# A change to a kernel

A Trainium2 kernel in Tile. Each change is traced through the code before it is run; then its result is given, and at the end why.

## The inputs

The reference program's inputs, by name, type and shape:

~~~text
x: float32 [625, 1024]
src: int32 [20000]
dst: int32 [20000]
edge_type_2: int32 [20000]
L0_gnn_ln_weight: float32 [1024]
L0_gnn_W_rel: float32 [2, 1024, 286]
L0_gnn_W_root: float32 [1024, 286]
L0_gnn_conv_bias: float32 [286]
L0_gnn_wo_weight: float32 [286, 1024]
L0_ffn_rW: float32 [1024, 8]
L0_ffn_rb: float32 [8]
L0_ffn_W1: float32 [8, 1024, 256]
L0_ffn_b1: float32 [8, 256]
L0_ffn_W2: float32 [8, 256, 1024]
L0_ffn_b2: float32 [8, 1024]
L0_ffn_sW1: float32 [2, 1024, 256]
L0_ffn_sb1: float32 [2, 256]
L0_ffn_sW2: float32 [2, 256, 1024]
L0_ffn_sb2: float32 [2, 1024]
~~~

## The kernel

This version passes the check below. Parts that the changes do not touch are left out, as marked.

~~~python
from contextlib import ExitStack
import concourse.bass as bass
import concourse.tile as tile
from concourse import mybir
from concourse._compat import with_exitstack
from concourse.masks import make_identity
F32 = mybir.dt.float32
F16 = mybir.dt.float16
BF16 = mybir.dt.bfloat16
F32R = mybir.dt.float32r
I32 = mybir.dt.int32
I16 = mybir.dt.int16
AF = mybir.ActivationFunctionType
ALU = mybir.AluOpType
AX = mybir.AxisListType
N = 625
D = 1024
E = 20000
R = 2
F = 286
H = 256
NE = 8
NS = 2
TP = 125
NT = N // TP
KD = D // 128
EP = 125
EC = E // EP
WD = 63
DB = 2
SH = 313
PACK = 4096
ROUND = 1.5 * 2.0**23
DEG = E // N
SLACK = 384
LOW = [max(0, (EP * c - SLACK) // DEG) for c in range(EC)]
SPAN = (EP - 1 + 2 * SLACK) // DEG + 2
GROUPS = (4,) * 4 + (8,) * 18
assert sum(GROUPS) == EC and LOW[-1] + SPAN >= N
QC = 32
NJ = 11
NH2 = 3
NM2 = NH2 + 1
NQ = NJ - NM2
YB = 1024
HS = 64
QS = 32
NM = 5
FK = 96
NFK = 3
HK = H // 128
LN_EPS = 1e-5
T5_EPS = 1e-6
# ... lines 54 to 77 left out
):
    nc = tc.nc
    const = ctx.enter_context(tc.tile_pool(name="const", bufs=1))
    big = ctx.enter_context(tc.tile_pool(name="big", bufs=1))
    small = ctx.enter_context(tc.tile_pool(name="small", bufs=3))
    rows = ctx.enter_context(tc.tile_pool(name="rows", bufs=3))
    wts = ctx.enter_context(tc.tile_pool(name="wts", bufs=2))
    psum = ctx.enter_context(tc.tile_pool(name="psum", bufs=1, space=bass.MemoryType.PSUM))
    def ps_acc(name):
        return psum.tile([128, 512], F32, tag="acc", name=name, bufs=5)
    def ps_mm(name):
        return psum.tile([128, 512], F32, tag="mm", name=name, bufs=3)
    def bcast_rows(v, parts):
        return bass.AP(tensor=v.tensor, offset=v.offset, ap=[[0, parts], [1, v.shape[0]]])
    src_i = const.tile([EP, EC], I32, name="src_i")
    dst_i = const.tile([EP, EC], I32, name="dst_i")
    ety_i = const.tile([EP, EC], I32, name="ety_i")
# ... lines 95 to 97 left out
    xh = big.tile([TP, NT, D], F32, name="xh")
    for t in range(NT):
        nc.sync.dma_start(xh[:, t, :], x[t * TP : (t + 1) * TP, :])
    NV = KD + (NS + NE) * HK
    vec = const.tile([NV, 128], F32, name="vec")
# ... lines 103 to 105 left out
    cb = const.tile([TP, F], F32, name="cb")
    nc.scalar.dma_start(cb, bcast_rows(conv_bias, TP))
    rb_t = const.tile([TP, NE], F32, name="rb_t")
    nc.scalar.dma_start(rb_t, bcast_rows(rb, TP))
    b2x = const.tile([NS + NE, D], F32, name="b2x")
    nc.scalar.dma_start(b2x[:NS], sb2)
    nc.scalar.dma_start(b2x[NS:], b2)
    rw_t = const.tile([128, KD, NE], F32, name="rw_t")
    nc.scalar.dma_start(rw_t, rW.rearrange("(k p) e -> p k e", p=128))
    gnn = ExitStack()
    gbig = gnn.enter_context(tc.tile_pool(name="gbig", bufs=1))
    oneh = gnn.enter_context(tc.tile_pool(name="oneh", bufs=5))
    grow = gnn.enter_context(tc.tile_pool(name="grow", bufs=2))
    wg = gbig.tile([128, KD, R + 1, F], F32, name="wg")
# ... lines 120 to 122 left out
    wo_t = gbig.tile([FK, NFK, D], F32, name="wo_t")
    FL = F - 2 * FK
# ... lines 125 to 128 left out
    def load_expert(i):
        w1 = wts.tile([128, KD, H], F32, tag="w1", name=f"w1_{i}")
        w2 = wts.tile([128, HK, D], F32, tag="w2", name=f"w2_{i}")
        nc.sync.dma_start(w1, experts[i][0].rearrange("(k p) h -> p k h", p=128))
        nc.sync.dma_start(w2, experts[i][1].rearrange("(k p) d -> p k d", p=128))
        loaded[i] = (w1, w2)
    KEYS = R * N
    iota = const.tile([128, KEYS], F16, name="iota")
    nc.gpsimd.iota(iota, pattern=[[1, KEYS]], base=0, channel_multiplier=0,
                   allow_small_or_imprecise_dtypes=True)
    ident = const.tile([128, 128], F32, name="ident")
    make_identity(nc, ident)
    lower = const.tile([TP, NE, NE], F32, name="lower")
# ... lines 142 to 144 left out
    srcf = const.tile([EP, EC], F32, name="srcf")
    nc.vector.tensor_copy(srcf, src_i)
    key = const.tile([EP, EC], F32, name="key")
    nc.vector.scalar_tensor_tensor(key, ety_i, float(N), dst_i, op0=ALU.mult, op1=ALU.add)
    def rsqrt(v, scale, eps, name):
        c = small.tile([TP, 4], F32, tag="rsq", name=name)
        nc.vector.tensor_scalar(c[:, 0:1], v, scale, eps, op0=ALU.mult, op1=ALU.add)
        nc.scalar.activation(c[:, 1:2], c[:, 0:1], AF.Sqrt)
        nc.vector.reciprocal(c[:, 2:3], c[:, 1:2])
        nc.vector.scalar_tensor_tensor(c[:, 3:4], c[:, 2:3], c[:, 0:1], c[:, 2:3],
                                       op0=ALU.mult, op1=ALU.mult)
        nc.vector.tensor_scalar(c[:, 3:4], c[:, 3:4], -0.5, 1.5, op0=ALU.mult, op1=ALU.add)
        r = small.tile([TP, 1], F32, tag="rsqo", name=name + "o")
        nc.vector.tensor_mul(r, c[:, 2:3], c[:, 3:4])
        return r
    def layernorm(row, h, name):
        st = small.tile([TP, 2, 6], F32, tag="st", name=name + "s")
        for s in range(2):
            nc.vector.bn_stats(st[:, s, :], row[:, s * 512 : (s + 1) * 512])
        mv = small.tile([TP, 2], F32, tag="mv", name=name + "m")
        nc.vector.bn_aggr(mv, st.rearrange("p a b -> p (a b)"))
        rstd = rsqrt(mv[:, 1:2], 1.0, LN_EPS, name + "r")
        nc.vector.tensor_scalar(h, row, mv[:, 0:1], rstd, op0=ALU.subtract, op1=ALU.mult)
    vT = const.tile([128, NV], F32, name="vT")
    def transpose_vec():
        p = ps_mm("p_vec")
        nc.tensor.transpose(p[:, :NV], vec, ident[:NV, :NV])
        nc.vector.tensor_copy(vT, p[:, :NV])
    hns = {}
    def norms(t):
        h = rows.tile([TP, D], F32, tag="h", name=f"h_{t}")
        layernorm(xh[:, t, :], h, f"ln1_{t}")
        hn = grow.tile([TP, D], F32, tag="hn", name=f"hn_{t}", bufs=1)
        ss = small.tile([TP, 1], F32, tag="ss", name=f"ss_{t}")
        nc.scalar.activation(hn, h, AF.Square, accum_out=ss)
        r2 = rsqrt(ss, 1.0 / D, T5_EPS, f"t5_{t}")
        nc.scalar.activation(hn, h, AF.Copy, scale=r2)
        nc.vector.tensor_add(xh[:, t, :], xh[:, t, :], h)
        hns[t] = hn
    nT = big.tile([128, KD, N], F32, tag="actT", name="nT")
# ... lines 185 to 197 left out
    CT = gbig.tile([128, NM, KEYS], F32, name="CT")
    PASSES = [(0, 418), (418, 418), (836, KEYS - 836)]
    def count_pass(i, between):
        c0, cn = PASSES[i]
        accs = [ps_acc(f"cnt_{i}_{m}") for m in range(NM)]
        for c in range(EC):
            oh_s = oneh.tile([EP, NM * 128], F16, tag="oh_s", name=f"ohs_{i}_{c}")
            nc.vector.tensor_scalar(oh_s, iota[:EP, : NM * 128], srcf[:, c : c + 1], None,
                                    op0=ALU.is_equal)
            oh_k = oneh.tile([EP, 418], F16, tag="oh_k", name=f"ohk_{i}_{c}")
# ... lines 208 to 218 left out
    P = gbig.tile([128, NM, R, F + 1], F32, name="P")
    nc.gpsimd.memset(P[:, :, :, F : F + 1], 1.0)
    agg = gbig.tile([TP, NT, F], F32, name="agg")
    rows_of = [min(128, N - 128 * m) for m in range(NM)]
    def project():
        for m in range(NM):
            n = rows_of[m]
            for r in range(R):
                p = ps_mm(f"p_rel_{m}_{r}")
                for k in range(KD):
                    nc.tensor.matmul(p[:n, :F], nT[:, k, m * 128 : m * 128 + n], wg[:, k, r, :],
                                     start=(k == 0), stop=(k == KD - 1))
                nc.scalar.copy(P[:n, m, r, :F], p[:n, :F])
        for d in range(NT):
            p = ps_mm(f"p_root_{d}")
            for k in range(KD):
                nc.tensor.matmul(p[:TP, :F], nT[:, k, d * TP : (d + 1) * TP], wg[:, k, R, :],
                                 start=(k == 0), stop=(k == KD - 1))
            nc.vector.tensor_add(agg[:, d, :], p[:TP, :F], cb)
    def aggregate(d, r):
        p = ps_mm(f"p_agg_{d}_{r}")
        at = r * N + d * TP
        for m in range(NM):
            n = rows_of[m]
            nc.tensor.matmul(p[:TP, : F + 1], CT[:n, m, at : at + TP], P[:n, m, r, :],
                             start=(m == 0), stop=(m == NM - 1))
        inv = small.tile([TP, 2], F32, tag="inv", name=f"inv_{d}_{r}")
        nc.vector.tensor_scalar(inv[:, 0:1], p[:TP, F : F + 1], 1.0, None, op0=ALU.max)
        nc.vector.reciprocal(inv[:, 1:2], inv[:, 0:1])
        nc.vector.scalar_tensor_tensor(agg[:, d, :], p[:TP, :F], inv[:, 1:2], agg[:, d, :],
                                       op0=ALU.mult, op1=ALU.add)
    els = {}
    def elu(d):
        z = agg[:, d, :]
        lo = grow.tile([TP, F], F32, tag="lo", name=f"lo_{d}")
        nc.vector.tensor_scalar(lo, z, 0.0, None, op0=ALU.min)
        nc.scalar.activation(lo, lo, AF.Exp)
        el = grow.tile([TP, NFK * FK], F32, tag="el", name=f"el_{d}", bufs=3)
        nc.vector.memset(el[:, F:], 0.0)
        nc.vector.tensor_scalar(el[:, :F], z, 0.0, None, op0=ALU.max)
        nc.vector.scalar_tensor_tensor(el[:, :F], lo, -1.0, el[:, :F], op0=ALU.add, op1=ALU.add)
        els[d] = el
    h2s = {}
    def output_proj(d):
# ... lines 263 to 266 left out
        eT = grow.tile([FK, NFK, TP], F32, tag="eT", name=f"eT_{d}")
        nc.scalar.copy(eT, pv)
        for s in range(2):
            cols = slice(s * 512, (s + 1) * 512)
            p = ps_acc(f"p_y_{d}_{s}")
            for k in range(NFK):
                n = FK if k < NFK - 1 else FL
                nc.tensor.matmul(p[:TP, :], eT[:n, k, :], wo_t[:n, k, cols],
                                 start=(k == 0), stop=(k == NFK - 1))
            nc.vector.tensor_add(xh[:, d, cols], xh[:, d, cols], p[:TP, :])
        h2 = rows.tile([TP, D], F32, tag="h", name=f"h2_{d}")
        layernorm(xh[:, d, :], h2, f"ln2_{d}")
        h2s[d] = h2
    def between0(c):
        t, at = divmod(c, EC // NT)
        if at == 8:
            norms(t)
        if at == 24:
            if t == 0:
                transpose_vec()
            to_columns(t, hns[t], nT, True)
# ... lines 288 to 293 left out
    h2T = big.tile([128, KD, N], F32, tag="actT", name="h2T")
    gates = const.tile([TP, NT, NE], F32, name="gates")
    def gate(d):
        p = ps_mm(f"p_gate_{d}")
        for k in range(KD):
            nc.tensor.matmul(p[:TP, :NE], h2T[:, k, d * TP : (d + 1) * TP], rw_t[:, k, :],
                             start=(k == 0), stop=(k == KD - 1))
        nc.vector.tensor_add(gates[:, d, :], p[:TP, :NE], rb_t)
# ... lines 302 to 310 left out
    hid = ctx.enter_context(tc.tile_pool(name="hid", bufs=2))
    for d in range(NT):
        gate(d)
    w = const.tile([TP, NT, NS + NE], F32, name="w")
    wT = const.tile([NS + NE, N], F32, name="wT")
    def route():
# ... lines 317 to 319 left out
        above = const.tile(full, F32, name="above")
        equal = const.tile(full, F32, name="equal")
# ... lines 322 to 325 left out
        sel = const.tile([TP, NT, NE], F32, name="sel")
        nc.vector.tensor_reduce(sel, above, axis=AX.X, op=ALU.add)
        nc.vector.tensor_scalar(sel, sel, 1.5, None, op0=ALU.is_lt)
        top = const.tile([TP, NT], F32, name="top")
        nc.vector.tensor_reduce(top, gates, axis=AX.X, op=ALU.max)
        ex = const.tile([TP, NT, NE], F32, name="ex")
# ... lines 332 to 335 left out
        tot = const.tile([TP, NT], F32, name="tot")
        nc.vector.tensor_reduce(tot, ex, axis=AX.X, op=ALU.add)
        inv = const.tile([TP, NT], F32, name="tot_inv")
        nc.vector.reciprocal(inv, tot)
        nc.vector.memset(w[:, :, :NS], 1.0 / NS)
        nc.vector.tensor_mul(w[:, :, NS:], ex, inv[:, :, None].to_broadcast(wide))
    def output_biases():
# ... lines 343 to 348 left out
        for d in range(NT):
            for s in range(2):
                cols = slice(s * 512, (s + 1) * 512)
                p = ps_acc(f"p_b2_{d}_{s}")
                nc.tensor.matmul(p[:TP, :], wT[:, d * TP : (d + 1) * TP], b2x[:, cols],
                                 start=True, stop=True)
                nc.vector.tensor_add(xh[:, d, cols], xh[:, d, cols], p[:TP, :])
    hTs = {}
    CUTS = ((0, 313), (313, N))
    def expert_in(i):
        w1, _ = loaded[i]
        hT = hid.tile([128, HK, N], F32, tag="hT", name=f"hT_{i}")
        for t in range(HK):
            b = KD + i * HK + t
            for a, z in CUTS:
                p = ps_mm(f"p_h_{i}_{t}_{a}")
                for k in range(KD):
                    nc.tensor.matmul(p[:, : z - a], w1[:, k, t * 128 : (t + 1) * 128],
                                     h2T[:, k, a:z], start=(k == 0), stop=(k == KD - 1))
                nc.scalar.activation(hT[:, t, a:z], p[:, : z - a], AF.Gelu, bias=vT[:, b : b + 1])
        hTs[i] = hT
    def expert_out(i, store):
        _, w2 = loaded[i]
        for d in range(NT):
            for s in range(2):
                cols = slice(s * 512, (s + 1) * 512)
                p = ps_acc(f"p_o_{i}_{d}_{s}")
                for k in range(HK):
                    nc.tensor.matmul(p[:TP, :], hTs[i][:, k, d * TP : (d + 1) * TP], w2[:, k, cols],
                                     start=(k == 0), stop=(k == HK - 1))
                nc.vector.scalar_tensor_tensor(xh[:, d, cols], p[:TP, :], w[:, d, i : i + 1],
                                               xh[:, d, cols], op0=ALU.mult, op1=ALU.add)
                if store:
                    nc.gpsimd.dma_start(out[d * TP : (d + 1) * TP, cols], xh[:, d, cols])
    for i in range(len(experts)):
        load_expert(i)
# ... lines 385 to 393 left out
def sparse_kernel(
    ctx: ExitStack,
    tc: tile.TileContext,
    flag,
# ... lines 398 to 417 left out
):
    nc = tc.nc
    def pool(stack, name, bufs=1, side="left", **kw):
        return stack.enter_context(tc.tile_pool(name=name, bufs=bufs, side=side,
                                                reuse_waits="tile", **kw))
    const = pool(ctx, "const")
    small = pool(ctx, "small", 3)
    banks_of = ExitStack()
    psum, nacc = [banks_of.enter_context(tc.tile_pool(name="psum", bufs=1, space=bass.MemoryType.PSUM))], [3]
    dram = ctx.enter_context(tc.tile_pool(name="dram", bufs=1, space=bass.MemoryType.DRAM))
    h2d = dram.tile([N, D], F32, name="h2d")
    x1d = dram.tile([N, D], F32, name="x1d")
    yt = dram.tile([2 * YB, D], F32, name="yt")
    def ps_acc(name):
        return psum[0].tile([128, 512], F32, tag="acc", name=name, bufs=nacc[0])
    def ps_mm(name):
        return psum[0].tile([128, 512], F32, tag="mm", name=name, bufs=3)
    def bcast_rows(v, parts):
        return bass.AP(tensor=v.tensor, offset=v.offset, ap=[[0, parts], [1, v.shape[0]]])
    gnn = ExitStack()
    gbig = pool(gnn, "gbig")
    gsum = pool(gnn, "gsum")
    rows = pool(gnn, "rows", NT)
    grow = pool(gnn, "grow", 2)
    cnts = ExitStack()
    cbig = pool(cnts, "cbig")
    crow = pool(cnts, "crow", 2)
    front = ExitStack()
    fbig = pool(front, "fbig", side="right")
    oneh = pool(front, "oneh", 5, side="right")
    PARTS = (slice(0, 112), slice(112, TP))
    hot = fbig.tile([128, 128], BF16, name="hot")
    nil = fbig.tile([1, 512], BF16, name="nil")
    nc.vector.memset(nil, 0.0)
    nc.vector.memset(hot, 1.0)
    EH = EC // 2
    rows_i = {}
    for name, v, eng in (("ety", edge_type, nc.sync), ("dst", dst, nc.scalar), ("src", src, nc.sync)):
        ti = (crow.tile([EH, 2 * EP], I32, tag="rest", name=f"{name}_i") if v is not src
              else grow.tile([EH, 2 * EP], I32, tag="lo", name=f"{name}_i"))
        eng.dma_start(ti, v.rearrange("(c p) -> c p", p=2 * EP))
        rows_i[name] = ti
    NV = KD + (NS + NE) * HK
    vec = fbig.tile([NV, 128], F32, name="vec")
    lnw = fbig.tile([KD, 128], F32, name="lnw")
    nc.scalar.dma_start(lnw, ln_w.rearrange("(k p) -> k p", p=128))
    xh = gsum.tile([128, NT, D], F32, name="xh")
    wg = fbig.tile([128, KD, R + 1, F], F32, name="wg")
    def load_x(t, n):
        nc.sync.dma_start(xh[:, t : t + n, :], bass.AP(tensor=x.tensor, offset=x.offset + t * TP * D,
                                                       ap=[[D, 128], [TP * D, n], [1, D]]))
    def load_w(r, w, *ks):
        for k in ks or (slice(0, KD),):
            nc.sync.dma_start(wg[:, k, r, :], w.rearrange("(k p) f -> p k f", p=128)[:, k])
# ... lines 472 to 476 left out
    for r in PARTS:
        nc.sync.dma_start(xh[r, NT - 1, :], x[(NT - 1) * TP + r.start : (NT - 1) * TP + r.stop, :])
    load_w(1, W_rel[1])
    load_w(R, W_root)
    low = fbig.tile([EH, 2, 2], F32, name="low")
    nc.gpsimd.iota(low[:, 0], pattern=[[EP, 2]], base=-SLACK, channel_multiplier=2 * EP,
                   allow_small_or_imprecise_dtypes=True)
    ident = const.tile([128, 128], F32, name="ident")
    make_identity(nc, ident)
    iota = fbig.tile([128, 128], F16, name="iota")
    nc.gpsimd.iota(iota, pattern=[[1, 128]], base=0, channel_multiplier=0,
                   allow_small_or_imprecise_dtypes=True)
    KR = 2 * SPAN
    onec = const.tile([128, 1], F32, name="onec")
    sixteenth = const.tile([TP, NT], F32, name="sixteenth")
    for t in range(NT):
        nc.gpsimd.memset(sixteenth[:, t : t + 1], 16.0 ** -t)
    mask = const.tile([TP, NT], I32, name="mask")
    for m in range(NT):
        nc.gpsimd.memset(mask[:, m : m + 1], 15 << 4 * m)
    lower = const.tile([TP, NE, NE], F32, name="lower")
    nc.gpsimd.iota(lower, pattern=[[1, NE], [-1, NE]], base=0, channel_multiplier=0,
                   allow_small_or_imprecise_dtypes=True)
    below = const.tile([TP, TP], F16, name="below")
    nc.gpsimd.iota(below, pattern=[[1, TP]], base=0, channel_multiplier=-1,
                   allow_small_or_imprecise_dtypes=True)
    it = const.tile([TP, 128], F16, name="it")
    nc.gpsimd.iota(it, pattern=[[1, 128]], base=0, channel_multiplier=0,
                   allow_small_or_imprecise_dtypes=True)
    tid = const.tile([TP, 2, NT], F16, name="tid")
# ... lines 507 to 509 left out
    kt = const.tile([1, 3, nt], F32, name="kt")
# ... lines 511 to 517 left out
    kq = const.tile([1, 4], F32, name="kq")
    nc.gpsimd.iota(kq, pattern=[[1, 4]], base=0, channel_multiplier=0, allow_small_or_imprecise_dtypes=True)
    nc.vector.memset(onec, 1.0)
    epsc = {}
    for i, eps in enumerate((LN_EPS, T5_EPS)):
        epsc[eps] = const.tile([TP, 1], F32, name=f"eps_{i}")
        nc.vector.memset(epsc[eps], eps)
    root = const.tile([TP, 1], F32, name="root")
    table = nc.scalar.activation(root, epsc[LN_EPS], AF.Sqrt)
    nc.gpsimd.memset(vec, 0.0)
    nc.gpsimd.dma_start(vec[KD : KD + NS * HK], sb1.rearrange("e (t p) -> (e t) p", p=128))
    nc.gpsimd.dma_start(vec[KD + NS * HK : NV], b1.rearrange("e (t p) -> (e t) p", p=128))
    cb = gbig.tile([TP, F], F32, name="cb")
    nc.sync.dma_start(cb, bcast_rows(conv_bias, TP))
    rb_t = const.tile([128, 2], F32, name="rb_t")
    nc.vector.memset(rb_t, 0.0)
# ... lines 534 to 536 left out
    join = const.tile([128, QC], F32, name="join")
# ... lines 538 to 540 left out
    bd = dram.tile([3, NS + NE, D], F32, name="bd")
# ... lines 542 to 545 left out
    b23 = const.tile([3 * QC, D], BF16, name="b23")
    def bias_parts():
        b2x = io.tile([3 * QC, D], F32, tag="io", name="b2x")
        nc.vector.memset(b2x, 0.0)
        for j in range(3):
            nc.gpsimd.dma_start(b2x[j * QC : j * QC + 3 * (NS + NE)], bd.rearrange("i e d -> (i e) d"))
        b2h = rt.tile([3 * QC, D], BF16, name="b2h")
        for j in range(3):
            with tc.issue_after(named.ins):
                nc.vector.tensor_copy(b2h, b2x)
            nc.scalar.copy(b23[j * QC : (j + 1) * QC], b2h[j * QC : (j + 1) * QC])
            if j < 2:
                nc.vector.tensor_sub(b2x, b2x, b2h)
    rw_t = const.tile([128, KD, QC], F32, name="rw_t")
    nc.vector.memset(rw_t[:, :, NE:], 0.0)
    nc.gpsimd.dma_start(rw_t[:, :, :NE], rW.rearrange("(k p) e -> p k e", p=128))
    wo_t = gbig.tile([128, 2, D], F32, name="wo_t")
    FL = F - QC
    nc.sync.dma_start(wo_t, wo[:256].rearrange("(t p) m -> p t m", p=128))
    agg = gbig.tile([128, NT, F], F32, name="agg")
    wo_4 = agg.rearrange("p t f -> p (t f)")[:, :D]
    nc.sync.dma_start(wo_4, bass.AP(tensor=wo.tensor, offset=wo.offset + FL * D,
                                    ap=[[0, 4], [D, QC], [1, D]]))
    wo_r = gbig.tile([128, D], F32R, name="wo_r")
    less = fbig.tile([128, 1], F32, name="less")
    for g in range(4):
        nc.gpsimd.memset(less[g * QC : (g + 1) * QC], -float(g % 2))
    def last_rows():
        with tc.issue_after(outs[-1].ins):
            nc.scalar.copy(wo_r, wo_4)
        nc.vector.scalar_tensor_tensor(wo_r, wo_r.bitcast(F32), less, wo_4, op0=ALU.mult, op1=ALU.add)
    zero = fbig.tile([128, 512], F32, name="zero")
# ... lines 578 to 580 left out
    SP_, KW_, VV_ = range(3)
    cols = fbig.tile([EP, 3, EC, 2], F16, name="cols")
    def edge_columns():
        rowf = crow.tile([EH, 2, 2 * EP], F32, tag="ct", name="rowf")
# ... lines 585 to 597 left out
    def key_columns(v, behind):
        with tc.issue_after(behind.ins):
            nc.scalar.copy(cols[:, KW_], pairs(v))
    def pairs(v):
        return v[:, :, None].to_broadcast([EP, EC, 2])
    def source_columns(v, behind):
        q = grow.tile([EP, 2, EC], F32, tag="el", name="q", bufs=3)
        with tc.issue_after(behind.ins):
            nc.vector.tensor_scalar(q[:, 0], v, -float(TP // 2), 1.0 / TP, op0=ALU.add, op1=ALU.mult)
        nc.vector.tensor_scalar(q[:, 1], q[:, 0], ROUND, -ROUND, op0=ALU.add, op1=ALU.add)
        nc.vector.scalar_tensor_tensor(cols[:, SP_], pairs(q[:, 1]), -float(TP), pairs(v),
                                       op0=ALU.mult, op1=ALU.add)
        nc.vector.tensor_scalar(cols[:, VV_].bitcast(I16), pairs(q[:, 1]), 4096.0, 7168.0,
                                op0=ALU.mult, op1=ALU.add)
    flagf = const.tile([1, 2], F32, name="flagf")
    deg = const.tile([TP, R * NT], F32, name="deg")
    def check():
        p = ps_mm("p_deg")
        nc.tensor.matmul(p[:1, : R * NT], onec[:TP], deg, start=True, stop=True)
        nc.vector.tensor_reduce(flagf[:, 0:1], p[:1, : R * NT], axis=AX.X, op=ALU.add)
        nc.vector.tensor_scalar(flagf[:, 0:1], flagf[:, 0:1], float(E), None, op0=ALU.not_equal)
    def rsqrt(v, eps, name, n=1):
        c = small.tile([TP, 4, NT], F32, tag="rsq", name=name)
        c = [c[:, i, :n] for i in range(4)]
        with ExitStack() as order:
            if n == 2:
                order.enter_context(tc.issue_after(second[1].ins))
            nc.scalar.activation(c[3], v, AF.Sqrt, bias=epsc[eps])
        nc.vector.reciprocal(c[0], c[3])
        nc.vector.scalar_tensor_tensor(c[1], v, eps, c[0], op0=ALU.add, op1=ALU.mult)
        nc.vector.scalar_tensor_tensor(c[2], c[1], -0.5, c[0], op0=ALU.mult, op1=ALU.mult)
        r = small.tile([TP, NT], F32, tag="rsqo", name=name + "o")[:, :n]
        nc.vector.scalar_tensor_tensor(r, c[2], 1.5, c[0], op0=ALU.add, op1=ALU.mult)
        return r
    def layernorm(row, h, name):
        st = small.tile([TP, 2, 6], F32, tag="st", name=name + "s")
        for s in range(2):
            nc.vector.bn_stats(st[:, s, :], row[:, s * 512 : (s + 1) * 512])
        mv = small.tile([TP, 2], F32, tag="mv", name=name + "m")
        nc.vector.bn_aggr(mv, st.rearrange("p a b -> p (a b)"))
        rstd = rsqrt(mv[:, 1:2], LN_EPS, name + "r")
        nc.vector.tensor_scalar(h, row, mv[:, 0:1], rstd, op0=ALU.subtract, op1=ALU.mult)
    vT = const.tile([128, NV], F32, name="vT")
    lT = const.tile([128, KD], F32, name="lT")
    def transpose_lnw():
        p = ps_mm("p_lnw")
        nc.tensor.transpose(p[:, :KD], lnw, ident[:KD, :KD])
        nc.scalar.copy(lT, p[:, :KD])
    def transpose_vec():
        p = ps_mm("p_vec")
        nc.tensor.transpose(p[:, :NV], vec, ident[:NV, :NV])
        nc.vector.tensor_copy(vT, p[:, :NV])
    hs = {}
    mv = const.tile([TP, NT, 2], F32, name="mv1")
    rstd = const.tile([TP, NT], F32, name="rstd")
    sc2 = const.tile([TP, 2, NT], F32, name="sc2")
    HALF = 576
    def spread(t, after):
        st = small.tile([TP, 2, 6], F32, tag="st", name=f"st_{t}")
        for s in range(2):
            with tc.issue_after(after.ins):
                nc.vector.bn_stats(st[:, s, :], xh[:TP, t, s * 512 : (s + 1) * 512])
        nc.vector.bn_aggr(mv[:, t, :], st.rearrange("p a b -> p (a b)"))
    def first_row():
        x0 = xh[:TP, 0, :]
        h = rows.tile([TP, D], F32, tag="h", name="h_0")
        part = fbig.tile([TP, 3], F32, name="part")
        with tc.issue_after(behind.ins):
            nc.vector.tensor_reduce(part[:, 0:1], x0[:, :HALF], axis=AX.X, op=ALU.add)
        with tc.issue_after(table.ins):
            nc.scalar.activation(h[:, HALF:], x0[:, HALF:], AF.Identity, accum_out=part[:, 1:2])
        last = nc.vector.tensor_scalar(part[:, 2:3], part[:, 0:1], part[:, 1:2], -1.0 / D, op0=ALU.add, op1=ALU.mult)
        moved = nc.scalar.activation(h[:, :384], x0[:, :384], AF.Identity, bias=part[:, 2:3])
        with tc.issue_after(last.ins):
            last = nc.vector.tensor_scalar(h[:, 384:], x0[:, 384:], part[:, 2:3], None, op0=ALU.add)
        hs[0] = h
        return last, moved
    def stats(t):
        spread(t, second[0] if t > 1 else first)
        neg = small.tile([TP, 1], F32, tag="neg", name=f"neg_{t}")
        last = nc.vector.tensor_scalar(neg, mv[:, t, 0:1], -1.0, None, op0=ALU.mult)
        h = rows.tile([TP, D], F32, tag="h", name=f"h_{t}")
        own, rest = (slice(0, 384), slice(384, D)) if t < 2 else (slice(0, D), None)
        with ExitStack() as order:
            if t == 1:
                order.enter_context(tc.issue_after(evicted[0].ins))
            moved = nc.scalar.activation(h[:, own], xh[:TP, t, own], AF.Identity, bias=neg)
        if rest:
            with tc.issue_after(last.ins):
                last = nc.vector.tensor_scalar(h[:, rest], xh[:TP, t, rest], neg, None, op0=ALU.add)
        if t == 1:
            second.extend((last, moved))
        hs[t] = h
        return last
    def scales(a, b):
        n = b - a
        var = mv[:, a:b, 1]
        nc.vector.tensor_copy(rstd[:, a:b], rsqrt(var, LN_EPS, f"ln1_{a}", n))
        ms = small.tile([TP, NT], F32, tag="ms", name=f"ms_{a}")
        nc.vector.tensor_mul(ms[:, :n], var, rstd[:, a:b])
        nc.vector.tensor_mul(ms[:, :n], ms[:, :n], rstd[:, a:b])
        r = rsqrt(ms[:, :n], T5_EPS, f"t5_{a}", n)
        nc.vector.tensor_mul(sc2[:, 0, a:b], r, rstd[:, a:b])
        nc.vector.tensor_mul(sc2[:, 1, a:b], sc2[:, 0, a:b], sixteenth[:, a:b])
    def add_h(t):
        nc.vector.scalar_tensor_tensor(xh[:TP, t, :], hs[t], rstd[:, t : t + 1], xh[:TP, t, :],
                                       op0=ALU.mult, op1=ALU.add)
    evicted, second = [], []
    nT = fbig.tile([128, KD, N], F32, name="nT")
    def to_columns(t, row, colT, scaled):
        for g in range(2):
# ... lines 709 to 716 left out
            elif scaled:
                for k in range(4):
                    a = nc.scalar.activation(o[:, k, :], pv[:, k, :], AF.Copy, scale=lT[:, k : k + 1])
            else:
                nc.scalar.copy(o, pv)
        if scaled and t == 0:
            evicted.extend((a, v))
    CT = cbig.tile([TP, NT, R * N], F32R, name="CT")
    outs = []
    def count_out(d, n, acc):
        xi = crow.tile([TP, R * WD], I32, tag="xi", name=f"xi_{d}")[:, : R * n]
        nc.scalar.activation(xi, acc[:, : R * n], AF.Copy, scale=256.0)
        five = [TP, NT, R * n]
        ct = crow.tile([TP, NT, R * WD], I32, tag="ct", name=f"ct_{d}")[:, :, : R * n]
        nc.vector.tensor_tensor(ct, xi[:, None, :].to_broadcast(five),
                                mask[:, :, None].to_broadcast(five), op=ALU.bitwise_and)
        for r in range(R):
            outs.append(nc.scalar.copy(CT[:, :, r * N + d : r * N + d + n],
                                       ct.rearrange("p t (d r) -> p t d r", r=R)[:, :, :, r]))
    def open_bank(b):
        acc = psum[0].tile([128, 512], F32, tag="cnt", name=f"cnt_{b}", bufs=2)
        nc.tensor.matmul(acc, nil[:, :128], nil, start=True, stop=False)
        return acc
    MAXG = max(GROUPS)
    ends = [R * TP * min(DB * (b + 1), NT) for b in range((NT + DB - 1) // DB)]
    made = {}
    def one_hots(c0, g):
        oh_s = oneh.tile([EP, MAXG, 128], F16, tag="oh_s", name=f"ohs_{c0}")
        oh_k = oneh.tile([EP, MAXG, KR], F16, tag="oh_k", name=f"ohk_{c0}")
        def both(what, n):
            return [EP, g, n // 2, 2], cols[:, what, c0 : c0 + g][:, :, None, :].to_broadcast([EP, g, n // 2, 2])
        def halves(v):
            return v.rearrange("p g (a b) -> p g a b", b=2)
        row = iota[:EP].rearrange("p (a b) -> p a b", b=2)
        shape, key = both(SP_, 128)
        os = halves(oh_s[:, :g, :])
        with ExitStack() as order:
            if c0 < 8:
                order.enter_context(tc.issue_after((second[0] if c0 else evicted[1]).ins))
            nc.vector.tensor_tensor(os, row[:, None].to_broadcast(shape), key, op=ALU.is_equal)
        last = nc.vector.tensor_tensor(os, os, both(VV_, 128)[1], op=ALU.mult)
        shape, key = both(KW_, KR)
        with tc.issue_after(last.ins):
            nc.vector.tensor_tensor(halves(oh_k[:, :g, :]), row[:, None, :SPAN].to_broadcast(shape), key,
                                    op=ALU.is_equal)
        return oh_s, oh_k, last
    def count_windows(between):
        accs = []
        c0 = 0
        for g in GROUPS:
            oh_s, oh_k = made.pop(c0) if c0 in made else one_hots(c0, g)[:2]
            for i in range(g):
                c = c0 + i
                a, z = R * LOW[c], R * min(LOW[c] + SPAN, N)
                for b, end in enumerate(ends):
                    base = ends[b - 1] if b else 0
                    f, t = max(a, base), min(z, end)
                    if f >= t:
                        continue
                    first = b == len(accs)
                    if first:
                        accs.append(opened.pop(b) if b in opened else open_bank(b))
                    last = c == EC - 1 or R * LOW[c + 1] >= end
                    nc.tensor.matmul(accs[b][:, f - base : t - base], oh_s[:, i, :], oh_k[:, i, f - a : t - a],
                                     start=False, stop=last)
                    if last:
                        for d in range(DB * b, min(DB * (b + 1), NT)):
                            for h in range(0, TP, WD):
                                count_out(d * TP + h, min(WD, TP - h), accs[b][:TP, R * (d * TP + h) - base :])
                between(c)
            c0 += g
    P = cbig.tile([TP, NT, R, 2, F + 2], F32R, name="P")
# ... lines 789 to 791 left out
    def project(i):
        r, m = divmod(i, NT)
        p = ps_acc(f"p_pr_{m}_{r}")
        for k in range(KD):
            nc.tensor.matmul(p[:TP, :F], nT[:, k, m * TP : (m + 1) * TP], wg[:, k, r, :],
                             start=(k == 0), stop=(k == KD - 1))
        if r < R:
            rest = crow.tile([TP, F], F32, tag="rest", name=f"rest_{m}_{r}")
            nc.scalar.activation(rest, p[:TP, :F], AF.Copy, scale=sc2[:, 1, m : m + 1])
            nc.scalar.copy(P[:, m, r, 0, :F], rest)
            nc.vector.tensor_sub(P[:, m, r, 1, :F], rest, P[:, m, r, 0, :F])
        else:
            nc.vector.scalar_tensor_tensor(agg[:TP, m, :], p[:TP, :F], sc2[:, 0, m : m + 1], cb,
                                           op0=ALU.mult, op1=ALU.add)
    def aggregate(d, r):
        p = (ps_acc if r and d in (1, 3, 4) else ps_mm)(f"p_agg_{d}_{r}")
        at = r * N + d * TP
        for m in range(NT):
            for i in range(2):
                nc.tensor.matmul(p[:TP, : F + 2], CT[:, m, at : at + TP], P[:, m, r, i],
                                 start=(m == 0 and i == 0), stop=(m == NT - 1 and i == 1))
        nc.scalar.copy(deg[:, R * d + r : R * d + r + 1], p[:TP, F : F + 1])
        inv = small.tile([TP, 2], F32, tag="inv", name=f"inv_{d}_{r}")
        nc.vector.tensor_scalar(inv[:, 0:1], p[:TP, F : F + 1], 1.0, None, op0=ALU.max)
        nc.vector.reciprocal(inv[:, 1:2], inv[:, 0:1])
        nc.vector.scalar_tensor_tensor(agg[:TP, d, :], p[:TP, :F], inv[:, 1:2], agg[:TP, d, :],
                                       op0=ALU.mult, op1=ALU.add)
    els = {}
    def elu(d):
        z = agg[:TP, d, :]
        lo = grow.tile([TP, F], F32, tag="lo", name=f"lo_{d}")
        nc.vector.tensor_scalar(lo, z, 0.0, None, op0=ALU.min)
        nc.scalar.activation(lo, lo, AF.Exp)
        el = grow.tile([TP, FL + 128], F32, tag="el", name=f"el_{d}", bufs=3)
        nc.vector.tensor_scalar(el[:, :F], z, 0.0, None, op0=ALU.max)
        nc.vector.scalar_tensor_tensor(el[:, :F], lo, -1.0, el[:, :F], op0=ALU.add, op1=ALU.add)
        nc.scalar.copy(el[:, F:].rearrange("p (g f) -> p g f", g=3),
                       el[:, FL:F][:, None, :].to_broadcast([TP, 3, QC]))
        els[d] = el
    eTs = {}
    def elu_columns(d):
        p = ps_mm(f"p_elT_{d}")
        pv = p[:, : 3 * TP].rearrange("p (k n) -> p k n", k=3)
        eT = grow.tile([128, 2, TP], F32, tag="eT", name=f"eT_{d}", bufs=NT - 1)
        eR = grow.tile([128, TP], F32R, tag="eR", name=f"eR_{d}", bufs=NT - 1)
        for k, a in enumerate((0, 128, FL)):
            nc.tensor.transpose(pv[:, k, :], els[d][:, a : a + 128], ident[:TP, :TP])
        nc.scalar.copy(eT, pv[:, :2])
        nc.scalar.copy(eR, pv[:, 2])
        nc.vector.tensor_sub(eR[64:], pv[64:, 2], eR[64:])
        eTs[d] = eT, eR
    h2s = {}
    def output_proj(d):
# ... lines 845 to 852 left out
        for s in range(2):
            at = slice(s * 512, (s + 1) * 512)
            nc.vector.tensor_add(xh[:TP, d, at], xh[:TP, d, at], ps[s][:TP, :])
        h2 = rows.tile([TP, D], F32, tag="h", name=f"h2_{d}")
        layernorm(xh[:TP, d, :], h2, f"ln2_{d}")
        h2s[d] = h2
        for g in PARTS:
            at = slice(d * TP + g.start, d * TP + g.stop)
            nc.gpsimd.dma_start(h2d[at, :], h2[g, :])
            nc.gpsimd.dma_start(x1d[at, :], xh[g, d, :])
    def warm(n):
        for _ in range(n):
            nc.tensor.matmul(scrap[:, :128], hot, hot, start=True, stop=True)
# ... lines 866 to 870 left out
    transpose_lnw()
    with tc.issue_after(turned[-1].ins):
        warm(16)
    last, moved = first_row()
    source_columns(sources, last)
    to_columns(0, hs[0], nT, True)
    key_columns(keys, evicted[0])
    after = {c: [] for c in range(EC)}
    def at(c, f, *args):
        after[c].append((f, args))
# ... lines 881 to 884 left out
    def clear():
        nc.gpsimd.memset(zero, 0.0)
        for a in range(2):
            to = bass.AP(tensor=yt.tensor, offset=yt.offset + (a * YB + 1) * D,
                         ap=[[NT * D, 128], [D // 2, 2 * NT], [1, D // 2]])
            nc.sync.dma_start(to, zero[:, None, :].to_broadcast([128, 2 * NT, D // 2]))
# ... lines 891 to 893 left out
    at(10, scales, 2, 4)
    at(14, scales, 4, NT)
    for i, c in enumerate((3, 12, 15, 20, 38, 56, 74, 90, 102, 112, 128, 144)):
        at(c, project, i + 1)
    def rows_of(d, *cs):
        for r, c in enumerate(cs):
            at(c, aggregate, d, r)
        at(cs[-1], elu, d)
        if d > 1:
            at(cs[-1], elu_columns, d - 2)
# ... lines 904 to 914 left out
    def between(c):
        for f, args in after[c]:
            if f is to_columns:
                args = (args[0], hs[args[0]], *args[2:])
            f(*args)
    oh_s, oh_k, first = one_hots(0, GROUPS[0])
# ... lines 921 to 923 left out
    scales(0, 2)
# ... lines 925 to 928 left out
    psum[0] = ctx.enter_context(tc.tile_pool(name="psum2", bufs=1, space=bass.MemoryType.PSUM, reuse_waits="tile"))
    nacc[0] = 5
    in_w = ExitStack()
    w1a = pool(in_w, "w1a", side="right").tile([128, NE, KD, H], F32, name="w1a")
    def load_w1(es):
        for e in es:
            nc.sync.dma_start(w1a[:, e], W1[e].rearrange("(k p) h -> p k h", p=128))
    load_w1(range(2))
    sh_in = ExitStack()
    for s in range(NT + 2):
        if s == 0:
# ... lines 940 to 945 left out
            sw1 = shi.tile([128, NS, KD, H], F32, name="sw1")
# ... lines 947 to 949 left out
            h2T = shi.tile([128, KD, N], F32, name="h2T")
# ... lines 951 to 961 left out
    w2a = pool(ctx, "w2a").tile([128, NE, HK, D], F32, name="w2a")
    for e in range(NE):
        nc.sync.dma_start(w2a[:, e], W2[e].rearrange("(k p) d -> p k d", p=128))
    CUTS = ((0, 313), (313, N))
    gT = rt.tile([128, 2, TP], F32, name="gT")
    gates = const.tile([TP, NT, NE], F32, name="gates")
# ... lines 968 to 970 left out
        for at in range(2):
# ... lines 972 to 984 left out
    w = const.tile([TP, NT, NS + NE], F32, name="w")
    wT = hid.tile([3 * QC, N], BF16, name="wT")
    sel = const.tile([TP, NT, NE], F16, name="sel")
    wide = [TP, NT, NE]
    def route():
# ... lines 990 to 993 left out
        above = rt.tile(full, F32, name="above")
        equal = rt.tile(full, F32, name="equal")
# ... lines 996 to 999 left out
        cnt = const.tile(wide, F32, name="cnt")
        nc.vector.tensor_reduce(cnt, above, axis=AX.X, op=ALU.add)
        nc.vector.tensor_scalar(sel, cnt, 1.5, None, op0=ALU.is_lt)
        top = const.tile([TP, NT], F32, name="top")
        nc.vector.tensor_reduce(top, gates, axis=AX.X, op=ALU.max)
        ex = const.tile(wide, F32, name="ex")
# ... lines 1006 to 1008 left out
        tot = const.tile([TP, NT], F32, name="tot")
        nc.vector.tensor_reduce(tot, ex, axis=AX.X, op=ALU.add)
        inv = const.tile([TP, NT], F32, name="tot_inv")
        nc.vector.reciprocal(inv, tot)
        nc.vector.memset(w[:, :, :NS], 1.0)
        nc.vector.tensor_mul(w[:, :, NS:], ex, inv[:, :, None].to_broadcast(wide))
    shT = hid.tile([128, NS, HK, N], F32, name="shT")
    def shared_in(i, t):
        b = KD + i * HK + t
        for a, z in CUTS:
            p = ps_acc(f"p_sh_{i}_{t}_{a}")
            for k in range(KD):
                nc.tensor.matmul(p[:, : z - a], sw1[:, i, k, t * 128 : (t + 1) * 128],
                                 h2T[:, k, a:z], start=(k == 0), stop=(k == KD - 1))
            nc.scalar.activation(shT[:, i, t, a:z], p[:, : z - a], AF.Gelu, bias=vT[:, b : b + 1])
    wab = const.tile([TP, 2, NT], F32, name="wab")
    tok = const.tile([128, NJ], I32, name="tok")
    row = const.tile([128, NJ], I32, name="row")
    ej = const.tile([1, nt + 4], I32, name="ej")
    def slots():
        nc.vector.tensor_scalar(below, below, 0.0, None, op0=ALU.is_gt)
        ones = const.tile([TP, TP], F16, name="ones")
# ... lines 1031 to 1043 left out
        ti = const.tile([TP, 4, NE], I32, name="ti")
# ... lines 1045 to 1048 left out
        sc = const.tile([TP, 4, 3, 2 * NE], F32, name="sc")
# ... lines 1050 to 1056 left out
        sh = const.tile([TP, 2], I32, name="sh")
        nc.vector.tensor_scalar(sh[:, 0:1], end_h[:, NE - 1 :], 1.0, None, op0=ALU.add)
        nc.vector.tensor_scalar(sh[:, 1:2], sh[:, 0:1], 1, None, op0=ALU.arith_shift_right)
        taken = const.tile([TP, 2], F32, name="taken")
        nc.vector.tensor_copy(taken[:, 0:1], sh[:, 1:2])
        nc.vector.tensor_scalar(taken[:, 1:2], taken[:, 0:1], -128.0, float(NJ * 128), op0=ALU.mult, op1=ALU.add)
        own = const.tile([TP, 5, NE], F32, name="own")
# ... lines 1064 to 1071 left out
        pos = const.tile(wide, F32, name="pos")
        nc.vector.tensor_tensor(pos, rank, own[:, 2][:, None, :].to_broadcast(wide), op=ALU.add)
        for i in range(2):
            inside = const.tile(wide, F32, name=f"inside_{i}")
# ... lines 1076 to 1078 left out
        gone = const.tile(wide, F32, name="gone")
# ... lines 1080 to 1082 left out
        m = const.tile([TP, 2, NT, NE], F32, name="m")
        nc.vector.scalar_tensor_tensor(m[:, 0], pos, -4096.0, sel, op0=ALU.add, op1=ALU.mult)
        nc.vector.tensor_mul(m[:, 1], pos, sel)
        ab = const.tile([TP, 2, NT], F32, name="ab")
# ... lines 1087 to 1093 left out
        full = const.tile([TP, 2, NT], I32, name="full")
        nc.vector.tensor_copy(full, ab)
        col = const.tile([TP, 2, NT], I32, name="col")
        nc.vector.tensor_scalar(col, full, 7, None, op0=ALU.arith_shift_right)
        nc.vector.tensor_scalar(full, full, 127, None, op0=ALU.bitwise_and)
        over = const.tile([TP, 5], F32, name="over")
# ... lines 1100 to 1106 left out
        pc = const.tile([TP, 2, 2, NT], F16, name="pc")
        nc.vector.tensor_copy(pc[:, 0], full)
        nc.vector.tensor_copy(pc[:, 1], col)
        oh = rt.tile([TP, 2, NT, 128], F16, name="oh")
        oj = const.tile([TP, 2, NT, NJ], F16, name="oj")
# ... lines 1112 to 1123 left out
        t = rt.tile([128, 2, NJ], F32, name="t")
# ... lines 1125 to 1129 left out
        for at in (0, NH2):
            k = kt[:, 0, at : at + NH2]
            nc.vector.tensor_tensor(k, k, taken[:1, 0:1].to_broadcast([1, NH2]), op=ALU.subtract)
        ge = const.tile([1, 2, nt, NE], F32, name="ge")
        es = const.tile([1, 2 * nt], F32, name="es")
# ... lines 1135 to 1142 left out
        gq = const.tile([1, 4, NE], F32, name="gq")
# ... lines 1144 to 1150 left out
    def weights_T():
        nc.vector.tensor_scalar(w[:, :, NS:], w[:, :, NS:], float(NS), None, op0=ALU.mult)
        NW_ = NS + NE
        part = rt.tile([TP, NT, 3 * QC], F32, name="part")
        nc.vector.memset(part, 0.0)
        near = const.tile([TP, NT, NW_], BF16, name="near")
# ... lines 1157 to 1178 left out
    hjT = mid.tile([128, NJ, HK, 128], F32, name="hjT")
    xts = ExitStack()
    xt = pool(xts, "xt", 2, side="right")
    _, e_of = nc.values_load_multi_w_load_instructions(
        ej, engines=[mybir.EngineType.PE, mybir.EngineType.Activation], min_val=0, max_val=NE - 1,
        skip_runtime_bounds_check_because="a count of eight ends at most, cut to seven")
    def parts(j):
        if j < NH2:
            return (0, HS, e_of[j]), (HS, 128, e_of[NH2 + j])
        if j < NM2:
            return [(QS * i, QS * (i + 1), e_of[nt + i]) for i in range(4)]
        return ((0, 128, e_of[NH2 + j - 1]),)
    xsT, p_hs, w1m = {}, {}, {}
    def fetch(j):
        xs = io.tile([128, D], F32, tag="io", name=f"xs_{j}")
# ... lines 1194 to 1196 left out
        t_ = xt.tile([128, KD, 128], F32, tag="xsT", name=f"xsT_{j}")
# ... lines 1198 to 1209 left out
        for jj, a, e in copies.get(j, ()):
            w1m[jj, a] = xt.tile([128, 1, KD, H], F32, tag="w1m", bufs=3, name=f"w1m_{jj}_{a}")
            with tc.issue_after(copied.ins):
                for k in range(0, KD, 2):
                    nc.scalar.copy(w1m[jj, a][:, :, k : k + 2], w1a[:, bass.ds(e, 1), k : k + 2])
    def expert_in(j):
        p = ps_mm(f"p_h_{j}")
        for k in range(KD):
            for a, b, e in parts(j):
                nc.tensor.matmul(p[a:b, :H], xsT[j][:, k, a:b],
                                 w1m[j, a][:, 0, k, :] if a else w1a[:, bass.ds(e, 1), k, :],
                                 start=(k == 0), stop=(k == KD - 1))
        h = xt.tile([128, H], F32, tag="hj", name=f"hj_{j}")
        nc.vector.tensor_copy(h, p[:, :H])
        p_hs[j] = h
    bT = vT[:, KD + NS * HK :].rearrange("p (e t) -> p e t", t=HK)
    def expert_mid(j):
        p = ps_mm(f"p_hT_{j}")
        for t in range(HK):
            nc.tensor.transpose(p[:, t * 128 : (t + 1) * 128], p_hs[j][:, t * 128 : (t + 1) * 128], ident)
        for t in range(HK):
            for a, b, e in parts(j):
                nc.scalar.activation(hjT[:, j, t, a:b], p[:, t * 128 + a : t * 128 + b], AF.Gelu,
                                     bias=bT[:, bass.ds(e, 1), t])
    whole = range(NM2, NJ)
    tiles = (*whole[:3], 0, whole[3], 1, whole[4], 2, *whole[5:], NH2)
# ... lines 1236 to 1248 left out
    sw2 = late.tile([128, NS, HK, D], F32, name="sw2")
    for i in range(NS):
        nc.sync.dma_start(sw2[:, i], sW2[i].rearrange("(k p) d -> p k d", p=128))
    x1 = late.tile([TP, NT, D], F32, name="x1")
# ... lines 1253 to 1255 left out
    ORDER = (*whole[:3], *range(NM2), *whole[3:])
    w2m = {}
    for j in ORDER:
        for a, _, e in parts(j)[1:]:
            for k in range(HK):
                w2m[j, a, k] = gat.tile([128, D], F32, tag="y", name=f"w2m_{j}_{a}_{k}")
                nc.scalar.copy(w2m[j, a, k][:, None, :], w2a[:, bass.ds(e, 1), k, :])
    sent = []
    for n, j in enumerate(ORDER):
        y = gat.tile([128, D], F32, tag="y", name=f"ys_{j}")
# ... lines 1266 to 1283 left out
    for d in range(NT):
        for a in range(2):
            at = a * YB + 1 + d * TP
            gs[d, a] = gat.tile([128, D], F32, tag="y", name=f"g_{d}_{a}")
            nc.sync.dma_start(gs[d, a], yt[at : at + 128, :])
    LATE = 2
    added = []
    def add(*args):
        with ExitStack() as order:
            if added:
                order.enter_context(tc.issue_after(added[-1].ins))
            added.append(nc.vector.scalar_tensor_tensor(*args, op0=ALU.mult, op1=ALU.add))
    def add_experts(d):
        for a in range(2):
            add(x1[:, d, :], gs[d, a][:TP], wab[:, a, d : d + 1], x1[:, d, :])
    def store(d, at):
        for g, eng in zip(PARTS, (nc.sync, nc.scalar)):
            eng.dma_start(out[d * TP + g.start : d * TP + g.stop, at], x1[g, d, at])
# ... lines 1302 to 1307 left out
        for at in ((0, 512), (512, D)) if d < NT - 1 else ((0, 512), (512, 768), (768, D)):
# ... lines 1309 to 1325 left out
def gnn_ffn_kernel(tc, *args):
    nc = tc.nc
    with tc.tile_pool(name="flags", bufs=1) as flags:
        flag = flags.tile([1, 1], I32, name="flag")
        sparse_kernel(tc, flag, *args)
        off = nc.values_load(flag, min_val=0, max_val=EC * 4 + 1)
        with tc.If(off > 0):
            dense_kernel(tc, *args)
_INS = [
# ... lines 1335 to 1338 left out
_OUTS = [((N, D), "float32")]
def kernel(**inputs):
# ... lines 1341 to 1347 left out
    for name in _INS:
        a = _np.ascontiguousarray(inputs[name])
        arrays[f"in_{name}_dram"] = a
        args.append(nc.dram_tensor(f"in_{name}_dram", a.shape, _mybir.dt.from_np(a.dtype), kind="ExternalInput").ap())
    for i, (shape, dtype) in enumerate(_OUTS):
        dt = _mybir.dt.from_np(_np.dtype(dtype))
        args.append(nc.dram_tensor(f"out_{i}_dram", shape, dt, kind="ExternalOutput").ap())
# ... lines 1355 to 1359 left out
~~~

## The check

Each version is built for the chip and then run in the instruction-level simulator with its race detector on. The run must end, and the outputs must be finite and agree with the reference within bounds. A version can fail by a data race, a semaphore race, a deadlock, NaN or inf, wrong values, a read of memory that it has not written, or a refusal by the build. The simulator fills memory that was never written with NaN and refuses most reads of bytes that still belong to an earlier tile. Tile gives a tile its slot at its first write; tiles of one tag take their slots in the order in which the code first writes them, while other ready work may be reordered; a deadlock over slots is found when the kernel is built. The race detector takes semaphore waits and drains, with what follows from them, as order. Queue order serves between TensorE's matmuls and transposes, except in the row-tile case below; on another engine it does not order a compute instruction's write after an earlier compute instruction's read, whatever the distance. It also counts as data races, when nothing orders them, two engines on one PSUM bank and 32-partition quadrant, reads included; two matmuls from different row tiles of one tiling mode into one bank and quadrant; and two Pool instructions in which different Q7 cores both read or both write the same 16 partitions, the cores being counted from each operand's start partition. A wait on an engine's compute instruction covers its earlier compute instructions. Most reads of SBUF or PSUM bytes last written under another tensor's name are refused, padding included.

## Change 1, to the kernel above

~~~diff
--- before.py
+++ after.py
@@ -619,10 +619,7 @@
     def rsqrt(v, eps, name, n=1):
         c = small.tile([TP, 4, NT], F32, tag="rsq", name=name)
         c = [c[:, i, :n] for i in range(4)]
-        with ExitStack() as order:
-            if n == 2:
-                order.enter_context(tc.issue_after(second[1].ins))
-            nc.scalar.activation(c[3], v, AF.Sqrt, bias=epsc[eps])
+        nc.scalar.activation(c[3], v, AF.Sqrt, bias=epsc[eps])
         nc.vector.reciprocal(c[0], c[3])
         nc.vector.scalar_tensor_tensor(c[1], v, eps, c[0], op0=ALU.add, op1=ALU.mult)
         nc.vector.scalar_tensor_tensor(c[2], c[1], -0.5, c[0], op0=ALU.mult, op1=ALU.mult)
@@ -649,8 +646,7 @@
         nc.vector.tensor_copy(vT, p[:, :NV])
     hs = {}
     mv = const.tile([TP, NT, 2], F32, name="mv1")
-    rstd = const.tile([TP, NT], F32, name="rstd")
-    sc2 = const.tile([TP, 2, NT], F32, name="sc2")
+    scale = const.tile([TP, 3, NT], F32, name="scale")
     HALF = 576
     def spread(t, after):
         st = small.tile([TP, 2, 6], F32, tag="st", name=f"st_{t}")
@@ -691,16 +687,20 @@
         return last
     def scales(a, b):
         n = b - a
-        var = mv[:, a:b, 1]
-        nc.vector.tensor_copy(rstd[:, a:b], rsqrt(var, LN_EPS, f"ln1_{a}", n))
-        ms = small.tile([TP, NT], F32, tag="ms", name=f"ms_{a}")
-        nc.vector.tensor_mul(ms[:, :n], var, rstd[:, a:b])
-        nc.vector.tensor_mul(ms[:, :n], ms[:, :n], rstd[:, a:b])
-        r = rsqrt(ms[:, :n], T5_EPS, f"t5_{a}", n)
-        nc.vector.tensor_mul(sc2[:, 0, a:b], r, rstd[:, a:b])
-        nc.vector.tensor_mul(sc2[:, 1, a:b], sc2[:, 0, a:b], sixteenth[:, a:b])
+        v = fbig.tile([TP, 2, NT], F32, name=f"ms_{a}")[:, :, :n]
+        c = fbig.tile([TP, 4, 2, NT], F32, name=f"roots_{a}")
+        c = [c[:, i, :, :n] for i in range(4)]
+        nc.vector.tensor_scalar(v[:, 0], mv[:, a:b, 1], LN_EPS, None, op0=ALU.add)
+        nc.vector.tensor_scalar(v[:, 1], mv[:, a:b, 1], 1.0 + T5_EPS, LN_EPS * T5_EPS, op0=ALU.mult, op1=ALU.add)
+        with tc.issue_after(second[1].ins):
+            nc.scalar.activation(c[3], v, AF.Sqrt)
+        nc.vector.reciprocal(c[0], c[3])
+        nc.vector.tensor_mul(c[1], v, c[0])
+        nc.vector.scalar_tensor_tensor(c[2], c[1], -0.5, c[0], op0=ALU.mult, op1=ALU.mult)
+        nc.vector.scalar_tensor_tensor(scale[:, :2, a:b], c[2], 1.5, c[0], op0=ALU.add, op1=ALU.mult)
+        nc.vector.tensor_mul(scale[:, 2, a:b], scale[:, 1, a:b], sixteenth[:, a:b])
     def add_h(t):
-        nc.vector.scalar_tensor_tensor(xh[:TP, t, :], hs[t], rstd[:, t : t + 1], xh[:TP, t, :],
+        nc.vector.scalar_tensor_tensor(xh[:TP, t, :], hs[t], scale[:, 0, t : t + 1], xh[:TP, t, :],
                                        op0=ALU.mult, op1=ALU.add)
     evicted, second = [], []
     nT = fbig.tile([128, KD, N], F32, name="nT")
@@ -797,11 +797,11 @@
                              start=(k == 0), stop=(k == KD - 1))
         if r < R:
             rest = crow.tile([TP, F], F32, tag="rest", name=f"rest_{m}_{r}")
-            nc.scalar.activation(rest, p[:TP, :F], AF.Copy, scale=sc2[:, 1, m : m + 1])
+            nc.scalar.activation(rest, p[:TP, :F], AF.Copy, scale=scale[:, 2, m : m + 1])
             nc.scalar.copy(P[:, m, r, 0, :F], rest)
             nc.vector.tensor_sub(P[:, m, r, 1, :F], rest, P[:, m, r, 0, :F])
         else:
-            nc.vector.scalar_tensor_tensor(agg[:TP, m, :], p[:TP, :F], sc2[:, 0, m : m + 1], cb,
+            nc.vector.scalar_tensor_tensor(agg[:TP, m, :], p[:TP, :F], scale[:, 1, m : m + 1], cb,
                                            op0=ALU.mult, op1=ALU.add)
     def aggregate(d, r):
         p = (ps_acc if r and d in (1, 3, 4) else ps_mm)(f"p_agg_{d}_{r}")
@@ -891,8 +891,7 @@
     at(50, clear)
     at(100, last_rows)
     at(30, transpose_vec)
-    at(10, scales, 2, 4)
-    at(14, scales, 4, NT)
+    at(14, scales, 3, NT)
     for i, c in enumerate((3, 12, 15, 20, 38, 56, 74, 90, 102, 112, 128, 144)):
         at(c, project, i + 1)
     def rows_of(d, *cs):
@@ -921,7 +920,7 @@
     made[0] = oh_s, oh_k
     stats(1)
     spread(0, stats(2))
-    scales(0, 2)
+    scales(0, 3)
     project(0)
     count_windows(between)
     front.close()
~~~

### Trace

1. The diff, hunk by hunk.
- `rsqrt`: the `n == 2` ordering block around the Sqrt goes; tags `rsq` and `rsqo` of `small` stay.
- Constants: `rstd` [TP, NT] and `sc2` [TP, 2, NT] become `scale` [TP, 3, NT] in `const`.
- `scales`: two `rsqrt` calls become one paired root over `v` [TP, 2, n] and `c` [TP, 4, 2, n], in new `fbig` tiles `ms_{a}` and `roots_{a}`; tag `ms` of `small` goes.
- `add_h`: reads `scale[:, 0, t]`.
- `project`: reads `scale[:, 2, m]` and `scale[:, 1, m]`.
- Schedule: `at(10, scales, 2, 4)` and `at(14, scales, 4, NT)` become `at(14, scales, 3, NT)`; `scales(0, 2)` becomes `scales(0, 3)`. No PSUM tile changes.

2. `rsqrt` after the edit. The printed caller left in this kernel is `layernorm`, `rsqrt(mv[:, 1:2], LN_EPS, name + "r")`, with n=1. The removed block acted only for n=2, so it never applied to this call. The edge it added was order without a wait; data order comes from tile dependencies, namely v written, Sqrt, reciprocal. No semaphore wait on data leaves with it. `epsc[T5_EPS]` is still written by a memset and merely goes unread here.

3. Is the algebra the same? Before, rstd = 1/sqrt(var + e1), with e1 = 1e-5. Then ms = var·rstd² = var/(var + e1), r = 1/sqrt(ms + e2), with e2 = 1e-6, and sc2[0] = r·rstd = 1/sqrt((ms + e2)(var + e1)). The product is var + e2·var + e2·e1 = var(1 + e2) + e1·e2. The new line is `mv[:, a:b, 1], 1.0 + T5_EPS, LN_EPS * T5_EPS, op0=ALU.mult, op1=ALU.add`, which is exactly that. `v[:, 0]` is var + e1.

4. The Newton step: is eps lost or counted twice? Before, `c[1]` was (v + eps)·c0, with the Sqrt taking eps as bias. Now v already includes eps, Sqrt has no bias, and `tensor_mul(c[1], v, c[0])` gives v·c0. `c[2]` = -0.5·v·c0², and the result is (c2 + 1.5)·c0, the correct refinement. At var = 1, c0 = 0.999995 for row 0, v·c0² is close to 1, and the result is c0 times about 1. Row 1 of the pair works alike. Differences are at rounding level, and the ScalarE root error is still squared away.

5. Which row goes where? `scale[:, :2, a:b]` gets row 0 = rstd and row 1 = the product. Row 2 is `scale[:, 1, a:b]` times `sixteenth[:, a:b]`. Old uses map as rstd to row 0 (`add_h`), sc2[0] to row 1 (root projection) and sc2[1] to row 2 (relation projections). All three printed readers agree with that map. A swap of rows 0 and 1 was the natural slip, and it is not present.

6. Shapes. For `scales(0, 3)`, n=3: v is [125, 2, 3] cut from [125, 2, 5], each `c[i]` is [125, 2, 3] from [125, 4, 2, 5], and `scale[:, :2, 0:3]` is [125, 2, 3]. For `scales(3, 5)`, n=2: [125, 2, 2] throughout, with target `scale[:, :2, 3:5]`. Partition is dim 0 in every operand, everything is fp32 in SBUF starting at partition 0, and VectorE's two-input instructions therefore start in one quadrant. The column operands `scale[:, i, t : t + 1]` are [TP, 1] fp32, a legal per-partition scalar. Columns n to 4 of v and c are never read, so NaN fill there is not touched.

7. First-write coverage, first call. `stats(1)` writes mv[:, 1]; `stats(2)` runs as the argument and writes mv[:, 2]; `spread(0, ...)` writes mv[:, 0]. `scales(0, 3)` is traced after all three, so mv[:, 0:3, 1] exists. `second` is extended inside `stats(1)` with `(last, moved)`, hence `second[1]` is a ScalarE instruction already traced.
Can `issue_after(second[1].ins)` close a cycle? The Sqrt depends on statistics and on `moved` of row 1; `moved` depends on `neg_1`, `xh` and the edge to `evicted[0]`. None of these depends on `scale`, so no cycle. The later call at c=14 only points further back.

8. Second call. `at(14, scales, 3, NT)` needs mv[:, 3] and mv[:, 4]. The calls of `stats(3)` and `stats(4)` are in left-out lines. The old schedule read mv[:, 3] at c=10 and mv[:, 4] at c=14, at the same registration place, so both were traced by then. The new call reads no column earlier than before. The only column moved earlier is 2, covered in step 7.

9. Readers of `scale`. `project(i)` takes m = i mod 5: project(0) follows scales(0, 3); c=3 gives m=1; c=12 gives m=2; c=15 gives m=3, after c=14; c=20 gives m=4; c=38 returns to m=0. Column 3 was available from c=10 and now only from c=14, and no projection sits in between.
Does an `add_h(3)` sit at c=10 to 13? The `at` calls of `add_h` are in left-out lines (881 to 884, or 904 to 914). The diff's context shows old lines 891 to 893 to be `clear`, `last_rows` and `transpose_vec`, so those are not it. Such a reader would read unwritten bytes; no printed line places one there. This stays open as a modest risk.

10. Slots of the new tiles. `fbig` has bufs=1. Are `ms_0` and `ms_3` one tag, or two? `epsc` tiles `eps_0` and `eps_1` come from one statement in a bufs=1 pool and are both live through `rsqrt`, so different names hold different slots. Even shared, ms_0's last reader (`tensor_mul(c[1], v, c[0])`) precedes ms_3's first write, so no deadlock follows. `front.close()` comes after `count_windows`, which includes c=14, so no new tile is used after its pool closes.

11. Bytes per partition, padded to 32. `fbig` gains 2·(64 + 160) = 448. `const` loses 32 + 64 and gains 64, `small` loses 3·32 = 96 for `ms`: net +320.
Printed tiles: right side `fbig` about 54080 and `oneh` 5·(2048 + 928) = 14880; left side `gbig` 19168, `gsum` 20480, `rows` 20480, `grow` about 13056, `cbig` 48064, `crow` 8384, `const` about 10600, `small` about 960. That is about 210150 of about 212,800, and any tiles in left-out lines would add to it. The total cannot be formed exactly; about 2.6 KB less any unseen tiles remains against 320 bytes of growth. Tight, but nothing printed shows an overflow.

12. Neighbours. VectorE writes v, ScalarE reads v and writes `c[3]`, VectorE reads it: Tile places the waits. `scale` columns 3:5 are written while ScalarE may be reading columns 0:3; these are disjoint, and overlap tracking covers any true dependence. The ScalarE function stays Sqrt, which `table` already activates.

13. Weighing. Algebra, rows, shapes, order edges and printed readers all close. The riskiest new access is the later availability of column 3: the printed projection m=3 is closed by c=15 following `at(14, scales, 3, NT)`. What remains is an unseen `add_h(3)` before c=14 and a space margin of unknown size. The forecast is a pass.

Verdict before the run: it passes the check (chance of passing: 84 in 100).

### Result

The version passed the check. It also gave the right result on a Trainium2 chip.

## Why change 1 passed

A near version read memory that it had not written, or went out of bounds:

~~~text
RuntimeError: Attempt to read data for sbuf tensor scale_212 (id: 47) accessed memory that's uninitialized
~~~

From that version to this one:

~~~diff
--- before.py
+++ after.py
@@ -892,5 +892,5 @@
     at(100, last_rows)
     at(30, transpose_vec)
-    at(16, scales, 2, NT)
+    at(14, scales, 3, NT)
     for i, c in enumerate((3, 12, 15, 20, 38, 56, 74, 90, 102, 112, 128, 144)):
         at(c, project, i + 1)
@@ -921,5 +921,5 @@
     stats(1)
     spread(0, stats(2))
-    scales(0, 2)
+    scales(0, 3)
     project(0)
     count_windows(between)
~~~

The weakest place is the split of `scale` columns against the projections. `project(i)` uses m = i mod 5 and reads `scale[:, 2, m : m + 1]` for r below R. The list `(3, 12, 15, 20, ...)` puts `project(2)` at c=12 and `project(3)` at c=15. Here `scales(0, 3)` writes columns 0 to 2 before `project(0)`, and `at(14, scales, 3, NT)` writes 3 and 4 before c=15.

The near version had `scales(0, 2)` and `at(16, scales, 2, NT)`: column 2 was still unwritten at c=12 and column 3 at c=15. Its message names `scale_212` and uninitialized memory, but no reader; likely `project(2)` at c=12, since an `add_h` could stand in left-out lines. A version can fail the check by a read of memory that it has not written, and most such reads are refused: a read of that kind must follow a write in the traced code, because Tile orders a read only after writes already traced.

The early call is legal because `spread(0, stats(2))` completes `mv` columns 0 to 2 first. The values hold too: (ms + e2)(var + e1) equals var(1 + e2) + e1·e2, the second row of `v`.

The trace in hindsight. Step 9 decided it, by laying the projection schedule against both `scales` calls, with step 7 for the early `mv` columns. Step 9 has one false phrase, "no projection sits in between": `project(2)` sits at c=12, between 10 and 14. It reads column 2, which `scales(0, 3)` wrote, so the conclusion stands. Step 8 rested on left-out calls of `stats(3)` and `stats(4)`, and step 9 left `add_h(3)` open. Step 11 could not total the space; its growth of 448 - 32 - 96 = 320 bytes recounts. The pass settles these: the build fits, and no read of `scale` or `mv` came before its write.

To carry over. When per-column precomputation is regrouped into different scheduled calls, list for each column the step that writes it and the first step that reads it, and do the same for the inputs of any column moved earlier.
